# A change to a kernel

A Trainium2 kernel in raw Bass. Each change is traced through the code before it is run; then its result is given, and at the end why.

## The inputs

From the reference program:

~~~python
kernel_name = 'mk_vit_tower_cls_d1_tok_img768_r4_f1ec3d'
~~~

The reference program's inputs, by name, type and shape:

~~~text
x: float32 [64, 3, 96, 96]
cls_tok: float32 [1, 1, 192]
L0_tok_W: float32 [192, 768]
L0_tok_b: float32 [192]
L0_attn_qkv_w: float32 [576, 192]
L0_attn_qkv_b: float32 [576]
L0_attn_ln_g: float32 [192]
L0_attn_ln_b: float32 [192]
L0_ffn_f_know: float32 [128, 192, 128]
L0_ffn_r_know: float32 [128, 128, 192]
L0_ffn_W_fk: float32 [192, 64]
L0_ffn_b_fk: float32 [64]
L0_ffn_W_rk: float32 [192, 64]
L0_ffn_b_rk: float32 [64]
L0_ffn_emb_fk: float32 [128, 64]
L0_ffn_emb_rk: float32 [128, 64]
~~~

## The kernel

This version passes the check below. Parts that the changes do not touch are left out, as marked.

~~~python
import numpy as np
import concourse.bass as bass
from concourse import mybir
from contextlib import ExitStack
F32 = mybir.dt.float32
BF16 = mybir.dt.bfloat16
I32 = mybir.dt.int32
U32 = mybir.dt.uint32
ALU = mybir.AluOpType
ACT = mybir.ActivationFunctionType
AX = mybir.AxisListType
BATCH, CH, IMG, PATCH = 64, 3, 96, 16
HP = IMG // PATCH
TOK = HP * HP + 1
D = 192
DH = D // 2
HEADS, HD = 12, 16
HEADS_PER_QUAD = 4
QUADS = HEADS // HEADS_PER_QUAD
HALVES = 2
LN_EPS = 1e-5
BETA = 0.2
SCALE = HD ** -0.5
G_IMG = 8
GROUPS = BATCH // G_IMG
TILES = G_IMG // 2
SPAN = 64 + TOK
PAD = TOK + 2
SUB = G_IMG // 2 * CH * HP
LINE = PATCH * IMG
VG = 3
VGROUPS = HEADS // VG
VW = HD + 1
EXPERTS, RANK, DS, TOPK = 128, 128, 64, 4
TOKENS = BATCH * TOK
ROWS = 128
TTILES = -(-TOKENS // ROWS)
PTOK = TTILES * ROWS
LAST = TOKENS - (TTILES - 1) * ROWS
DONE = [TOKENS if g == GROUPS - 1 else (g + 1) * G_IMG * TOK for g in range(GROUPS)]
READY = [0] + [DONE[g] // ROWS for g in range(GROUPS - 1)] + [TTILES]
BATCHES = ((0, READY[4]), (READY[4], TTILES))
W = 64
SPREAD = max(hi - lo for lo, hi in BATCHES)
MAX_BLOCKS = (SPREAD * ROWS * TOPK + EXPERTS * (W - 1)) // W
SB = 2
RING = 4
BODY = SB * RING
OWNED = BODY * ROWS // W
STEPS = -(-MAX_BLOCKS // OWNED)
BLOCKS = STEPS * OWNED
SLOTS = BLOCKS * W
PHASES = ((0, 0), (0, 1), (1, 0), (1, 1))
DEPTH = (4, 3)
PAIRS = RING // 2
# ... lines 56 to 61 stand in the diff
CHUNK = 16
FREED = EXPERTS // 2
EARLY = FREED * 256 // (CHUNK * D)
TO_CHUNK = 404
def tiles_of(g):
    return list(range(READY[g - 1], READY[g])) if g >= 1 else []
def ring_order():
    uses = [("pixels", 0, u) for u in range(4)]
    uses += [("project", 0, n) for n in range(2)] + [("pixels", 1, u) for u in range(4)]
    for g in range(GROUPS):
        if g + 1 < GROUPS:
            uses += [("project", g + 1, n) for n in range(2)]
        uses += [("turned", t, 0) for t in tiles_of(g)]
        if g + 2 < GROUPS:
            uses += [("pixels", g + 2, u) for u in range(4)]
        uses += [("logits", t, 0) for t in tiles_of(g)]
    return {use: n for n, use in enumerate(uses)}
ZEROED = (3, 3, 4, 4)
RING_USE = ring_order()
SLOT_PARTS = {GROUPS - 2: (2, 1, 1, 1, 1, 1, 1, 1), GROUPS - 1: (2, 2, 2, 2, 1, 0, 0, 0)}
SCATTERED = (0, 1)
def tower(nc, x, cls_tok, tok_w, tok_b, qkv_w, qkv_b, ln_g, ln_b,
          f_know, r_know, w_fk, b_fk, w_rk, b_rk, emb_fk, emb_rk, out):
    ctx = ExitStack()
    with ctx:
        phase = [ctx]
        def sb(name, shape, dt=F32):
            return phase[0].enter_context(nc.sbuf_tensor(name, shape, dt))
        def sem(name):
            return ctx.enter_context(nc.semaphore(name))
        bank = [ctx.enter_context(nc.psum_tensor(f"bank{i}", [128, 512], F32)) for i in range(8)]
        h2_dram = nc.dram_tensor("h2_dram", [PTOK, D], F32, kind="Internal").ap()
        wide_dram = [nc.dram_tensor(f"wide_dram{b}", [SLOTS, D], F32, kind="Internal").ap() for b in range(2)]
        mid_dram = [nc.dram_tensor(f"mid_dram{b}", [SLOTS, RANK], F32, kind="Internal").ap() for b in range(2)]
        ident = sb("ident", [128, 128])
        ones = sb("ones", [128, 128])
        before = sb("before", [128, 128], BF16)
        after = sb("after", [128, 128], BF16)
        upto = sb("upto", [128, 128], BF16)
        ones_bf = sb("ones_bf", [128, 1], BF16)
        iota_n = sb("iota_n", [128, EXPERTS])
        iota_blk = sb("iota_blk", [128, BLOCKS])
        r_mat = sb("r_mat", [DH + 1, 2, 2 * EXPERTS])
        phase[0] = ExitStack()
        h2a = sb("h2a", [ROWS, BATCHES[0][1], D])
        phase[0].close()
        phase[0] = ExitStack()
        xs = [sb(f"xs{r}", [ROWS, SB, D]) for r in range(RING)]
        phase[0].close()
        phase[0] = ctx
        h2a_room = sb("h2a_room", [ROWS, BATCHES[0][1], D])
        h2b = sb("h2b", [ROWS, TTILES - BATCHES[0][1], D])
        mv2 = sb("mv2", [ROWS, TTILES, 2])
        rs2 = sb("rs2", [ROWS, TTILES])
        st2 = sb("st2", [ROWS, TTILES, 6])
        va2 = sb("va2", [ROWS, TTILES])
        rt2 = sb("rt2", [ROWS, TTILES])
        nb2 = sb("nb2", [ROWS, TTILES])
        idxf = sb("idxf", [ROWS, TTILES, 2, TOPK])
        wts = sb("wts", [ROWS, TTILES, 2, TOPK])
        slots = sb("slots", [ROWS, TTILES, 2 * TOPK], I32)
        owner = sb("owner", [1, 2, 2, BLOCKS], I32)
        last_i = sb("last_i", [1, STEPS], I32)
        need = sb("need", [1, STEPS], I32)
        step_has = sb("step_has", [1, 2, STEPS])
        steps_f = sb("steps_f", [1, 2])
# ... lines 128 to 158 left out
        x2b = sb("x2b", [ROWS, SPREAD, D])
        rank = []
        phase[0] = ExitStack()
        rank.append(sb("rank0", [ROWS, BATCHES[0][1], 2 * EXPERTS]))
        phase[0].close()
        phase[0] = ExitStack()
        os_pair = [sb(f"os_pair{i}", [ROWS, SB * ROWS // W, D]) for i in range(2)]
        xsT = [sb("xsT0", [128, SB * 256])]
        phase[0].close()
        phase[0] = ctx
        rank0_room = sb("rank0_room", [ROWS, BATCHES[0][1], 2 * EXPERTS])
# ... lines 170 to 184 left out
        xsT += [sb(f"xsT{i}", [128, SB * 256]) for i in range(1, RING)]
# ... lines 186 to 307 left out
        xb_ready = sem("xb_ready")
# ... lines 309 to 321 left out
        scattered = [sem(f"scattered{b}") for b in range(2)]
# ... lines 323 to 330 left out
        xs_loaded = [[sem(f"xs_loaded{p}_{r}") for r in range(RING)] for p in range(4)]
# ... lines 332 to 335 left out
        y_stored = [[sem(f"y_stored{p}_{r}") for r in range(RING)] for p in range(4)]
# ... lines 337 to 342 left out
        def each_step(engine, used, first, body, last=None):
# ... lines 344 to 357 left out
        def h2_tile(t):
            return h2a[:, t, :] if t < BATCHES[0][1] else h2b[:, t - BATCHES[0][1], :]
        def last_tile(t):
            return x2b[:, t, :] if t < BATCHES[0][1] else h2b[:, t - BATCHES[0][1], :]
# ... lines 362 to 368 left out
        def _(sp):
            sp.sem_inc(stored, 1)
            for p in range(4):
                for r in range(RING):
# ... lines 373 to 396 left out
            def zero_slots(g):
                for i, dram, width, groups in ((0, wide_dram[0], D, range(0, 3)), (1, wide_dram[1], D, range(3, 6)),
# ... lines 399 to 405 left out
            def store_group(g):
                sp.wait_ge(h2_ready, TILES * (g + 1))
                for a in range(2):
                    rows = h2_dram[bass.ds(g * G_IMG * TOK, G_IMG * TOK), :]
                    view = rows.rearrange("(t a n) d -> n t a d", a=2, n=TOK)
# ... lines 411 to 420 left out
            def reload(g):
# ... lines 422 to 425 left out
                first = BATCHES[0][1]
# ... lines 427 to 460 left out
            def load_rows(ph, s, r):
                layer, b = PHASES[ph]
                src, width = ((wide_dram[b], D), (mid_dram[b], RANK))[layer]
                rows = src[bass.ds((s * RING + r) * (SB * ROWS), SB * ROWS), :]
                sp.dma_start(xs[r][:, :, 0:width], rows.rearrange("(k p) d -> p k d", p=ROWS))\
                  .then_inc(xs_loaded[ph][r], 16)
            def load_r(n, landed):
                dst = matrices[:, n * CHUNK * D:(n + 1) * CHUNK * D].rearrange("p (n k) -> p n k", k=D)
                sp.dma_start(dst, r_view[:, n * CHUNK:(n + 1) * CHUNK, :]).then_inc(landed, 16)
            def expert_rows(ph, ahead):
                layer, b = PHASES[ph]
                out_width = (RANK, D)[layer]
                used = sp.value_load(steps_used[0:1, b, layer:layer + 1], min_val=MIN_STEPS, max_val=STEPS)
                def store(s, r, copied):
                    sp.wait_ge(y_copied[ph], copied)
                    rows = wide_dram[b][bass.ds(s * (RING * SB * ROWS) + r * (SB * ROWS), SB * ROWS), 0:out_width]
                    sp.dma_start(rows.rearrange("(k p) d -> p k d", p=W), os_rows(r)[:, :, 0:out_width])\
                      .then_inc(y_stored[ph][r], 16)
                def load_pair(s, q):
                    for r in (2 * q, 2 * q + 1):
                        sp.wait_ge(t_filled[ph], s * RING + (r + 1))
                        load_rows(ph, s, r)
                def store_pair(s, q, copied):
                    for r in (2 * q, 2 * q + 1):
                        store(s, r, copied + (r + 1))
                def next_rows(s):
                    load_pair(s, 0)
                    store_pair(s - 2, 1, s * RING)
                    load_pair(s, 1)
                    store_pair(s - 1, 0, s * RING + RING)
                load_pair(1, 0)
                load_pair(1, 1)
                store_pair(0, 0, 2 * RING)
                if ph == 1:
                    half = sp.value_load(half_used[0:1, 0:1], min_val=2, max_val=STEPS)
                    with sp.Fori(2, STEPS) as s, sp.If(s < half):
                        next_rows(s)
                    for n in range(EARLY):
                        with sp.If(half + n < used):
                            s = half + n
                            s.max_val = STEPS - 1
                            next_rows(s)
                        if n == 0:
                            sp.wait_ge(y_filled[ph], half * RING)
                        load_r(n, r_early)
                    with sp.Fori(EARLY, STEPS) as n, sp.If(half + n < used):
                        s = half + n
                        s.max_val = STEPS - 1
                        next_rows(s)
                else:
                    each_step(sp, used, 2, next_rows)
                if ahead:
                    ahead()
                def first_pair(q):
                    for r in (2 * q, 2 * q + 1) if ahead else ():
                        sp.wait_ge(t_filled[ph], used * RING + (r + 1))
                        load_rows(ph + 1, 0, r)
                first_pair(0)
                store_pair(used - 2, 1, used * RING)
                first_pair(1)
                store_pair(used - 1, 0, used * RING + RING)
                store_pair(used - 1, 1, used * RING + RING)
            def expert_end(ph):
                layer, b = PHASES[ph]
                used = sp.value_load(steps_used[0:1, b, layer:layer + 1], min_val=MIN_STEPS, max_val=STEPS)
                for r in range(RING):
                    sp.wait_ge(y_stored[ph][r], used * 16 + 1)
                    if ph < 3:
                        sp.sem_inc(y_stored[ph + 1][r], 1)
                sp.sem_inc(experts_done[ph], 1)
            def rows_of_second():
                sp.wait_ge(scattered[1], 64 * (BATCHES[1][1] - BATCHES[1][0]))
                sp.wait_ge(plan_ev[1], 4)
            def mid_rows(b):
# ... lines 535 to 540 stand in the diff
            expert_rows(1, None)
            load_r(EARLY, r_late[0])
            expert_end(1)
            for n in range(1, EXPERTS // CHUNK - EARLY):
                load_r(EARLY + n, r_late[n])
            mid_rows(0)
            for r in range(RING):
                load_rows(2, 0, r)
            expert_rows(2, lambda: mid_rows(1))
            expert_end(2)
            expert_rows(3, None)
            expert_end(3)
            for t in range(TTILES):
                n = ROWS if t < TTILES - 1 else LAST
                sp.wait_ge(rows_ready, t + 1)
                sp.dma_start(out[t * ROWS:t * ROWS + n, :], last_tile(t)[0:n]).then_inc(rows_out, 16)
            sp.wait_ge(rows_out, 16 * TTILES)
        @block.gpsimd
        def _(pool):
            step = [0]
            def link(ins):
                step[0] += 1
                ins.then_inc(pool_step, 1)
                pool.wait_ge(pool_step, step[0])
            pool.memset(zeros[:], 0.0).then_inc(consts, 1)
            link(pool.memset(ident[:], 0.0))
            link(pool.affine_select(out=ident[:], in_=ident[:], compare_op=ALU.not_equal, fill=1.0,
                                    base=0, pattern=[[-1, 128]], channel_multiplier=1))
            link(pool.iota(part_i[:], pattern=[[0, 1]], base=0, channel_multiplier=1))
            pool.memset(ones[:], 1.0).then_inc(consts, 1)
            def head_masks():
                link(pool.memset(head_mask[:], 1.0))
                link(pool.affine_select(out=head_mask[:], in_=head_mask[:], compare_op=ALU.is_ge, fill=0.0,
                                        base=0, pattern=[[-TOK, VG], [0, VW]], channel_multiplier=1))
                pool.affine_select(out=head_mask[:], in_=head_mask[:], compare_op=ALU.is_ge, fill=0.0,
                                   base=TOK - 1, pattern=[[TOK, VG], [0, VW]], channel_multiplier=-1)\
                    .then_inc(consts, 1)
            def routing_constants():
                link(pool.memset(before[:], 1.0))
                link(pool.affine_select(out=before[:], in_=before[:], compare_op=ALU.is_gt, fill=0.0,
                                        base=0, pattern=[[1, 128]], channel_multiplier=-1))
                link(pool.memset(after[:], 1.0))
                link(pool.affine_select(out=after[:], in_=after[:], compare_op=ALU.is_ge, fill=0.0,
                                        base=0, pattern=[[-1, 128]], channel_multiplier=1))
                link(pool.memset(upto[:], 1.0))
                link(pool.affine_select(out=upto[:], in_=upto[:], compare_op=ALU.is_ge, fill=0.0,
                                        base=0, pattern=[[1, 128]], channel_multiplier=-1))
                link(pool.iota(iota_n[:], pattern=[[1, EXPERTS]], base=0, channel_multiplier=0,
                               allow_small_or_imprecise_dtypes=True))
                link(pool.iota(iota_blk[:], pattern=[[1, BLOCKS]], base=0, channel_multiplier=0,
                               allow_small_or_imprecise_dtypes=True))
                pool.memset(ones_bf[:], 1.0).then_inc(consts, 1)
            def regroup(g1, s):
                pool.wait_ge(lines_loaded[s], 16 * (g1 + 1))
                take(pool)
                if not (isinstance(g1, int) and g1 == 0):
                    pool.wait_ge(ring_filled, RING_USE["pixels", g1 - 1, 2 * s + 1] + 1)
                    take(pool)
                for half in range(HALVES):
                    w = LINE // HALVES
                    src = lines[s][:, half * w:(half + 1) * w].rearrange("q (r w c) -> q w r c", r=8, c=PATCH)
                    dst = patches[s][:, half].rearrange("q w (r c) -> q w r c", c=PATCH)
                    last = pool.tensor_copy(dst, src)
                last.then_inc(patches_ready, 1)
            def sums(g, k):
                n = QUADS * G_IMG
# ... lines 607 to 649 left out
            def scatter_x2(b, t):
                if t == BATCHES[b][0]:
                    pool.wait_ge(zeroed[b], 16 * 3)
                pool.wait_ge(slot_ready, t + 1)
                if b == 1:
                    pool.wait_ge(xb_ready, t - BATCHES[1][0] + 1)
                take(pool)
                for e in range(TOPK):
                    pool.indirect_dma_start(wide_dram[b], bass.IndirectOffsetOnAxis(ap=slots[:, t, e:e + 1], axis=0),
                                            x2b[:, t - BATCHES[b][0], :], None)\
                        .then_inc(scattered[b], 16)
            for g in range(GROUPS - 1):
                if g == GROUPS - 2:
                    for t in SCATTERED:
                        scatter_x2(0, t)
                    pool.wait_ge(scattered[0], 64 * len(SCATTERED))
                group(g, min(3, GROUPS - 1 - g))
            def gather(layer, b, t):
                i = t % 2
                for e in range(TOPK):
                    k = layer * TOPK + e
                    pool.indirect_dma_start(gat[i][:, e, :], None, wide_dram[b],
# ... lines 672 to 680 left out
            for b, (lo, hi) in enumerate(BATCHES):
# ... lines 682 to 692 left out
            for b, (lo, hi) in enumerate(BATCHES):
# ... lines 694 to 701 left out
            for b, (lo, hi) in enumerate(BATCHES):
# ... lines 703 to 710 left out
        def _(pe):
            pe.sem_inc(p_transposed, 2)
            for p in range(4):
                pe.sem_inc(t_filled[p], RING)
# ... lines 715 to 882 left out
            def route_transpose(t):
# ... lines 884 to 886 left out
                src = x2b[:, t, :] if t < BATCHES[0][1] else x2t[t % 3][:]
# ... lines 888 to 898 left out
            def ranks(t, mat, done):
                first = t in (BATCHES[0][0], BATCHES[1][0])
# ... lines 901 to 904 left out
            def ranks_before(t):
                pe.wait_ge(hot_ready, t + 1)
                if t == BATCHES[1][0]:
# ... lines 908 to 925 left out
            def attention(g):
# ... lines 927 to 930 left out
                planned = bool(old) and old[-1] + 1 == BATCHES[0][1]
# ... lines 932 to 954 left out
                if n_old > 2:
                    ranks_before(old[2])
                turn(g, 3)
                attend(g, 2)
                if n_old > 2:
                    ranks_after(old[2])
                if more > 0:
                    project(g + 1, 2)
                attend(g, 3)
                for t in ts:
                    route_transpose(t)
                if more > 1:
                    for s in range(2):
                        to_pixels(g + 2, s)
                if planned:
                    plan(0, 0)
                for t in ts:
                    route_logits(t)
                if more > 1:
                    for j in range(TILES):
                        embed(g + 2, j, False)
                        if planned and j % 2 == 1:
                            plan(0, 1 + j // 2)
                if more > 0:
                    project_values(g + 1, more > 1)
            pe.wait_ge(consts, 2)
            for s in range(2):
                to_pixels(0, s)
            pe.wait_ge(tok_loaded, 16)
            token_weights()
            for j in (0, 1):
                embed(0, j, True)
            pe.wait_ge(qkv_loaded, 16)
            projection_weights()
            for j in (2, 3):
                embed(0, j, True)
            pe.wait_ge(w_loaded, 16 * 10)
            projection_biases()
            router_weights()
            turn_xn(0)
            pe.wait_ge(weights_ready, 1)
            for n in range(QUADS):
                project(0, n)
            for s in range(2):
                to_pixels(1, s)
            for j in range(TILES):
                embed(1, j, False)
                if j < 3:
                    router(j)
            project_values(0, True)
            for g in range(GROUPS):
                attention(g)
            pe.wait_ge(consts, 4)
            t0, t1, t2 = tiles_of(GROUPS - 1)
            e0, e1, e2 = tiles_of(GROUPS)
            pe.wait_ge(o_read, TILES * GROUPS + 1)
            pe.wait_ge(scores_read, TILES * GROUPS + 2)
            pe.wait_ge(ring_emptied, 2 + max(RING_USE.values()) + 1)
            ranks_before(t0)
            def end_transpose(t, half):
                pe.wait_ge(x2t_ready, t + 1)
                for j in range(2):
                    c = half * 256 + j * ROWS
                    last = pe.transpose(bank[7][0:DH, c:c + ROWS], x2t[t % 3][:, j * DH:(j + 1) * DH], ident[:])
                return last
            def end_logits(t, half):
# ... lines 1021 to 1027 stand in the diff
                elif k == 1:
                    ranks_after(t1)
                    ranks_before(t2)
                    end_transpose(e0, 0)
                    end_transpose(e1, 1).then_inc(end_filled, 1)
                elif k == 2:
                    pe.wait_ge(end_copied, 2)
                    end_transpose(e2, 0)
                    end_logits(e0, 1).then_inc(end_filled, 1)
                    ranks_after(t2)
                elif k == 3:
                    pe.wait_ge(end_copied, 4)
                    end_logits(e1, 0)
                    end_logits(e2, 1).then_inc(end_filled, 1)
                elif k == 4:
                    ranks_before(e0)
                elif k == 5:
                    ranks_after(e0)
                    ranks_before(e1)
                elif k == 6:
                    ranks_after(e1)
                    ranks_before(e2)
                elif k == 7:
# ... lines 1051 to 1056 stand in the diff
                kp = (DH, RANK)[layer]
                width = (RANK, D)[layer]
                used = pe.value_load(steps_used[0:1, b, layer:layer + 1], min_val=MIN_STEPS, max_val=STEPS)
                def transposed(s, r):
                    pe.wait_ge(xs_loaded[ph][r], 16 * (s + 1))
                    pe.wait_ge(t_copied[ph], s * RING + r + 1)
                    for k in range(SB):
                        for j in range(parts):
                            src = xs[r][:, k, j:D:2] if layer == 0 else xs[r][:, k, 0:RANK]
                            c = k * 256 + j * ROWS
                            last = pe.transpose(bank[r % 2][0:kp, c:c + ROWS], src, ident[:])
                    last.then_inc(t_filled[ph], 1)
                def products(s, r, starts):
                    pe.wait_ge(t_copied[ph], s * RING + r + 3)
                    pe.wait_ge(y_copied[ph], s * RING + (2 * RING + r + 1 - DEPTH[layer]))
                    first = 2 + 2 * ((s * RING + r) % 3)
                    for k in range(SB):
                        for half in range(2):
                            out_bank, n = (bank[Y_BANK[r]], 2 * k + half) if layer == 0 else (bank[first + k], half)
                            for j in range(parts):
                                c = k * 256 + j * ROWS + half * W
                                last = pe.matmul(
                                    out_bank[0:W, n * width:(n + 1) * width], xsT[r][0:kp, c:c + W],
                                    matrices[0:kp, bass.ds(starts[(r * SB + k) * 2 + half] + j * ROWS, width)],
                                    start=j == 0, stop=j == parts - 1)
                    last.then_inc(y_filled[ph], 1)
                pieces = [pe.value_load(need[0:1, s:s + 1], min_val=0, max_val=EXPERTS // CHUNK - 1)
                          for s in range(SHARED if ph == 0 else 0)]
                for n in range(WARM[ph]):
                    pe.matmul(bank[0][:, 0:ROWS], ident[:], ones[:], start=True, stop=True)
                if ph == 2:
                    pe.wait_ge(r_late[-1], 16)
                for r in range(2):
                    transposed(0, r)
                def owners(s):
                    _, values = nc.values_load_multi_w_load_instructions(
                        owner[0:1, b, layer, bass.ds(s * OWNED, OWNED)], engines=[mybir.EngineType.PE],
                        min_val=0, max_val=(EXPERTS - 1) * (256, D)[layer],
                        skip_runtime_bounds_check_because="owner is clamped to the experts where it is computed")
                    return values
                def step(s):
                    starts = owners(s)
                    if ph == 0 and s <= SHARED:
                        pe.wait_ge(f_ready, pieces[s] + 1 if s < SHARED else EXPERTS // CHUNK)
                    for q in range(PAIRS):
                        if q == 0:
                            for r in (2, 3):
                                transposed(s, r)
                        elif s + 1 < MIN_STEPS:
                            for r in (0, 1):
                                transposed(s + 1, r)
                        elif s + 1 < STEPS:
                            with pe.If(s + 1 < used):
                                for r in (0, 1):
# ... lines 1111 to 1118 stand in the diff
                    pe.wait_ge(plan_ev[0], 4)
                if ph == 1:
                    pe.wait_ge(plan_ev[1], 4)
                if ph == 2:
                    pe.wait_ge(r_early, 16 * EARLY)
                    for landed in r_late[:-1]:
                        pe.wait_ge(landed, 16)
                if ph == 3:
                    for i in range(2):
                        pe.wait_ge(mid_out[i], 64 * len(range(i, TTILES, 2)))
                experts(ph)
        @block.scalar
        def _(act):
            act.sem_inc(ring_emptied, 2)
            act.sem_inc(pT_copied, 1)
            act.sem_inc(y_copied[0], 2 * RING)
            for p in range(4):
                act.sem_inc(t_copied[p], 2)
            act.wait_ge(consts, 1)
            for a, n, w in ((pixT[:].rearrange("p a b c d -> p (a b c) d"), HALVES * CH * G_IMG, 64),
                            (qk_pad[0][:], 2 * QUADS * G_IMG, PAD), (qk_pad[1][:], 2 * QUADS * G_IMG, PAD)):
                act.activation(a, zeros[:, None, 0:w].to_broadcast([128, n, w]), ACT.Copy)\
                   .then_inc(cleared, 1)
            act.wait_ge(cleared, 3)
            def pixels(g1):
                for u in range(4):
                    s, half = divmod(u, 2)
                    n = RING_USE["pixels", g1, u]
                    act.wait_ge(ring_filled, n + 1)
                    if u == 0 and not (isinstance(g1, int) and g1 == 0):
                        act.wait_ge(patch_done, 2 * g1)
                    src = bank[n % 2][:, 0:HP * SUB].rearrange("p (k b n) -> p k b n", k=CH, b=4)
                    dst = pixT[:, half, :, s * 4:(s + 1) * 4, 1:TOK]
                    act.activation(dst, src, ACT.Copy).then_inc(ring_emptied, 1)
            def copy_xnT(g):
                for f in range(2):
                    act.wait_ge(xn_transposed, 2 * g + f + 1)
                    src = bank[2 + 3 * f][0:DH, :].rearrange("p (k a n) -> p k a n", k=2, a=4)[:, :, :, 0:TOK]
                    act.activation(xnT[:, :, 4 * f:4 * f + 4, :], src, ACT.Copy).then_inc(xnT_copied, 1)
            def replicate(g):
                act.wait_ge(xnT_copied, 2 * (g + 1))
                act.activation(xnT_rep[:], xnT[:].rearrange("p k (i o) n -> p (k i) o n", o=1)
                               .to_broadcast([DH, 2 * G_IMG, VG, TOK]), ACT.Copy).then_inc(rep_ready, 1)
            def pad(g, m, copies=(0, 1)):
                n = RING_USE["project", g, (5 - m) // 2]
                q = m // QUADS
                if m % 2 == 1 and copies[0] == 0:
                    act.wait_ge(ring_filled, n + 1)
                src = bank[n % 2][64 * (m % 2):64 * (m % 2) + 64, 0:G_IMG * TOK].rearrange("p (i n) -> p i n", n=TOK)
                for c in copies:
                    half = slice(64 * c, 64 * c + 64)
                    ins = act.activation(qk_pad[g % 2][half, m * G_IMG:(m + 1) * G_IMG, 1:1 + TOK], src, ACT.Identity,
                                         bias=qk_bias[half, m:m + 1], scale=qk_scale[half, q:q + 1])
                if copies[-1] == 0:
                    return
                if m == 3:
                    ins.then_inc(keys_padded, 1)
                elif m % 2 == 0:
                    ins.then_inc(ring_emptied, 1)
            def quads(g):
                act.wait_ge(cat_ready, 2 * g + 1)
                for hh in range(HEADS_PER_QUAD):
                    last = act.activation(k_quad[:, :, hh, :], qk_pad[g % 2][:, QUADS * G_IMG:, 1:1 + TOK],
                                          ACT.Copy, scale=head_rows[:, hh:hh + 1])
                last.then_inc(quad_ready, 1)
            def exps(g, j):
# ... lines 1185 to 1191 left out
            def route_x2(t):
                act.wait_ge(nb2_ready, READY.index(max(r for r in READY if r <= t)) + 1)
                if t < BATCHES[0][1]:
                    dst = x2b[:, t, :]
                else:
                    dst = x2t[t % 3][:]
                    if t >= BATCHES[0][1] + 3:
# ... lines 1199 to 1220 left out
                if t in READY[1:]:
                    act.wait_ge(wt_step, 4 * READY.index(t))
                for r in range(2):
                    act.activation(escr[:, r, :], logit[i][:, r, :], ACT.Exp, bias=nmax[i][:, r:r + 1],
                                   accum_out=zsum[:, i, r:r + 1])
                    last = act.activation(etop[:, i, r, :], top8[i][:, r, 0:TOPK], ACT.Exp,
                                          bias=nmax[i][:, r:r + 1])
                last.then_inc(exp_done, 1)
                act.wait_ge(exp_done, t + 1)
            def route_rank(t):
                b = int(t >= BATCHES[1][0])
                act.wait_ge(rank_filled, t + 1)
                act.activation(rank[b][:, t - BATCHES[b][0], :], bank[3][:, 0:256], ACT.Copy).then_inc(rank_copied, 1)
            def attention(g):
                more = GROUPS - 1 - g
                ts = tiles_of(g)
                old = tiles_of(g - 1)
                n_old = len(old)
                exps(g, 0)
                if n_old > 0:
                    route_rank(old[0])
                exps(g, 1)
                copy_pT(g, 0)
                copy_pT(g, 1)
                if more > 0:
                    copy_xnT(g + 1)
                exps(g, 2)
                if n_old > 1:
                    route_rank(old[1])
                for t in ts:
                    route_x2(t)
                if more > 0:
                    pad(g + 1, 5)
                copy_pT(g, 2)
                exps(g, 3)
                if more > 0:
                    pad(g + 1, 4)
                if n_old > 2:
                    route_rank(old[2])
                copy_pT(g, 3)
                if more > 0:
                    pad(g + 1, 3)
                    pad(g + 1, 2)
                if n_old > 2:
                    route_exp(old[2])
                for t in ts:
                    route_T(t)
                if more > 1:
                    pixels(g + 2)
                for t in ts:
                    route_logit(t)
                if more > 0:
                    replicate(g + 1)
                    quads(g + 1)
                for t in ts[0:2] if more > 0 else []:
                    route_exp(t)
            pixels(0)
            copy_xnT(0)
            act.wait_ge(weights_ready, 1)
            for m in (5, 4, 3, 2):
                pad(0, m)
            pixels(1)
            replicate(0)
            quads(0)
            for g in range(GROUPS):
                attention(g)
            t0, t1, t2 = tiles_of(GROUPS - 1)
# ... lines 1288 to 1297 stand in the diff
                                   bias=nb2[:, t:t + 1], scale=rs2[:, t:t + 1]).then_inc(xb_ready, 1)
            def end_T(t, half):
                act.activation(x2T[t % 3][0:DH].rearrange("p j n -> p (j n)"),
                               bank[7][0:DH, half * 256:(half + 1) * 256], ACT.Copy).then_inc(end_copied, 1)
            def end_logit(t, half):
# ... lines 1303 to 1309 stand in the diff
                        route_x2(t)
                    route_exp(t0)
                elif k == 1:
                    act.wait_ge(end_filled, 1)
                    end_T(e0, 0)
                    end_T(e1, 1)
                    route_rank(t2)
                    route_exp(t1)
                elif k == 2:
                    act.wait_ge(end_filled, 2)
                    end_T(e2, 0)
                    end_logit(e0, 1)
                    route_exp(t2)
                elif k == 3:
                    act.wait_ge(end_filled, 3)
# ... lines 1325 to 1330 stand in the diff
                    route_rank(e1)
                    second_rows(lo + 2, lo + 3)
                elif k == 6:
                    route_rank(e2)
                    second_rows(lo + 4, lo + 5)
                elif k == 7:
                    second_rows(lo + 6, lo + 7)
                elif k == 8:
                    second_rows(lo + 8)
                    route_exp(e0)
                elif k == 9:
                    second_rows(lo + 9)
# ... lines 1343 to 1348 stand in the diff
                kp = (DH, RANK)[layer]
                width = (RANK, D)[layer]
                used = act.value_load(steps_used[0:1, b, layer:layer + 1], min_val=MIN_STEPS, max_val=STEPS)
                def results(s, r):
                    act.wait_ge(y_filled[ph], s * RING + r + 1)
                    act.wait_ge(y_stored[ph][r], 16 * s + 1)
                    if layer == 0:
                        last = act.activation(os_rows(r)[:, :, 0:width],
                                              bank[Y_BANK[r]][0:W, :].rearrange("p (n w) -> p n w", w=width), ACT.Copy)
                    else:
                        first = 2 + 2 * ((s * RING + r) % 3)
                        for k in range(SB):
                            src = bank[first + k][0:W, 0:2 * width].rearrange("p (n w) -> p n w", w=width)
                            last = act.activation(os_rows(r)[:, 2 * k:2 * k + 2, :], src, ACT.Copy)
                    last.then_inc(y_copied[ph], 1)
# ... lines 1364 to 1371 stand in the diff
                            act.wait_ge(t_filled[ph], s * RING + (RING + r + 1))
                            src = bank[r % 2][0:kp, :].rearrange("p (k c) -> p k c", k=SB)[:, :, 0:parts * ROWS]
                            dst = xsT[r][0:kp, :].rearrange("p (k c) -> p k c", k=SB)[:, :, 0:parts * ROWS]
                            act.activation(dst, src, ACT.Copy).then_inc(t_copied[ph], 1)
                        if q > 0:
                            pair_results(s, q - 1)
                        elif s > 0:
                            pair_results(s - 1, PAIRS - 1)
                each_step(act, used, 0, step, lambda s: pair_results(s, PAIRS - 1))
                if ph < 3:
                    act.wait_ge(y_copied[ph], used * RING + 2 * RING)
                    act.sem_inc(y_copied[ph + 1], 2 * RING)
            act.wait_ge(plan_ev[0], 4)
            for ph in range(4):
                if ph == 1:
                    act.wait_ge(plan_ev[1], 4)
                experts(ph)
        @block.vector
        def _(dve):
            step = [0]
            def link(ins):
                step[0] += 1
                ins.then_inc(dve_step, 1)
                dve.wait_ge(dve_step, step[0])
            dve.sem_inc(scores_read, 2)
            dve.sem_inc(o_read, 1)
            dve.sem_inc(res_used, 1)
            def root_guess(y, a, steps):
                dve.tensor_scalar(y.bitcast(I32), a.bitcast(I32), -0.5, float(0x5f3759df), ALU.mult, ALU.add)\
                   .then_inc(steps, 1)
            def root_newton(y, a, t, steps, n, i):
                dve.wait_ge(steps, n + 3 * i + 1)
                dve.tensor_tensor(t, y, y, ALU.mult).then_inc(steps, 1)
                dve.wait_ge(steps, n + 3 * i + 2)
                dve.scalar_tensor_tensor(t, t, -0.5, a, ALU.mult, ALU.mult).then_inc(steps, 1)
                dve.wait_ge(steps, n + 3 * i + 3)
                dve.scalar_tensor_tensor(y, t, 1.5, y, ALU.add, ALU.mult).then_inc(steps, 1)
            ROOT = 10
            def inverse_root(y, a, t, steps, n):
                root_guess(y, a, steps)
                for i in range(3):
                    root_newton(y, a, t, steps, n, i)
                dve.wait_ge(steps, n + ROOT)
            dve.wait_ge(consts, 2)
            dve.tensor_scalar(part_b[:, 0:1], part_i[:], 6, 1, ALU.logical_shift_right, ALU.bitwise_and)
            link(dve.tensor_scalar(part_b[:, 1:2], part_i[:], 4, 3, ALU.logical_shift_right, ALU.bitwise_and))
            dve.tensor_copy(part_head[:], part_b[:, 1:2])
            link(dve.tensor_copy(neigh[:], part_b[:, 0:1]))
            for hh in range(HEADS_PER_QUAD):
                dve.tensor_scalar(head_rows[:, hh:hh + 1], part_head[:], float(hh), None, ALU.is_equal)
            link(dve.tensor_scalar(tmp_col[:], neigh[:], 0.0, SCALE * (1 + BETA), ALU.is_equal, ALU.mult))
            link(dve.scalar_tensor_tensor(qk_scale[:, 0:1], neigh[:], -SCALE * BETA, tmp_col[:], ALU.mult, ALU.add))
            link(dve.memset(qk_scale[:, 1:2], 1.0))
            fills = [0]
            fill_banks = [bank[(3, 4, 6, 7)[n % 4]] for n in range(15)] + [bank[3]] * 3
            def got():
                fills[0] += 1
                dve.wait_ge(setup_ps, fills[0])
                return fill_banks[fills[0] - 1]
            for b in (va, rr, rt):
                dve.memset(b[:], 1.0)
            for kt in range(CH * HALVES):
                b = got()
                dve.tensor_copy(tok_wT[:, kt, :], b[:, 0:D]).then_inc(setup_ev, 1)
            def projections():
                for c in range(6):
# ... lines 1438 to 1588 left out
            slot_parts = [(t, part) for t in range(*BATCHES[0]) for part in range(2)]
# ... lines 1590 to 1619 left out
            def attention(g, columns):
# ... lines 1621 to 1623 left out
                planned = bool(old) and old[-1] + 1 == BATCHES[0][1]
# ... lines 1625 to 1716 left out
            def plan(b, part):
                if part == 0:
                    dve.wait_ge(hot_used, BATCHES[b][1])
# ... lines 1720 to 1759 left out
            def slot(b, t, part):
                i = t % 2
                if part == 0:
                    dve.tensor_tensor(srank[:], rank[b][:, t - BATCHES[b][0], :], base_b[:], ALU.add).then_inc(slot_step, 1)
# ... lines 1764 to 1797 left out
            for t in range(*BATCHES[1]):
# ... lines 1799 to 1845 left out
~~~

## The check

Each version is built for the chip and then run in the instruction-level simulator with its race detector on. The run must end, and the outputs must be finite and agree with the reference within bounds. A version can fail by a data race, a semaphore race, a deadlock, NaN or inf, wrong values, a read of memory that it has not written, or a refusal by the build. The simulator fills memory that was never written with NaN and refuses most reads of bytes that still belong to an earlier tile.

## Change 1, to the kernel above

~~~diff
--- before.py
+++ after.py
@@ -56,6 +56,7 @@
 VALUE_BANK = (4, 6, 2, 5)
 WARM = (24, 0, 24, 16)
 SHARED = 3
+ROUTED = 11
 MIN_STEPS = -(-min(hi - lo for lo, hi in BATCHES) * ROWS * TOPK // (OWNED * W))
 assert MIN_STEPS > SHARED
 Y_BANK = (2, 4, 5, 6)
@@ -535,6 +536,9 @@
                 for i in range(2):
                     sp.wait_ge(mid_out[i], 64 * len(range(i, BATCHES[b][1], 2)))
             sp.wait_ge(plan_ev[0], 4)
+            sp.wait_ge(scattered[0], 64 * BATCHES[0][1])
+            for r in range(RING):
+                load_rows(0, 0, r)
             expert_rows(0, rows_of_second)
             expert_end(0)
             sp.dma_start(x2b[:, 0:BATCHES[0][1], :], h2_tiles[:, 0:BATCHES[0][1], :]).then_inc(h2x_loaded, 16)
@@ -1021,7 +1025,7 @@
                 c = half * 256
                 pe.matmul(bank[7][:, c:c + 256], x2T[t % 3][:, 0, :], r_mat[:, 0, :], start=True, stop=False)
                 return pe.matmul(bank[7][:, c:c + 256], x2T[t % 3][0:DH, 1, :], r_mat[0:DH, 1, :], start=False, stop=True)
-            def beside(k):
+            def ahead(k):
                 if k == 0:
                     ranks_after(t0)
                     ranks_before(t1)
@@ -1051,6 +1055,8 @@
                     ranks_after(e2)
                 elif k < 11:
                     plan(1, k - 8)
+            for k in range(ROUTED):
+                ahead(k)
             def experts(ph):
                 layer, b = PHASES[ph]
                 parts = (2, 1)[layer]
@@ -1111,8 +1117,6 @@
                                     transposed(s + 1, r)
                         for r in (2 * q, 2 * q + 1):
                             products(s, r, starts)
-                            if ph == 0 and s < SHARED:
-                                beside(s * RING + r)
                 each_step(pe, used, 0, step)
             for ph in range(4):
                 if ph == 0:
@@ -1288,10 +1292,6 @@
             e0, e1, e2 = tiles_of(GROUPS)
             lo, hi = BATCHES[1]
             route_rank(t0)
-            act.wait_ge(scattered[0], 64 * BATCHES[0][1])
-            for r in range(RING):
-                rows = wide_dram[0][r * (SB * ROWS):(r + 1) * (SB * ROWS), :]
-                act.dma_start(xs[r][:], rows.rearrange("(k p) d -> p k d", p=ROWS)).then_inc(xs_loaded[0][r], 16)
             def second_rows(*ts):
                 for t in ts:
                     act.activation(x2b[:, t - lo, :], h2_tile(t), ACT.Identity,
@@ -1303,7 +1303,7 @@
                 act.wait_ge(top_ready, 2 * t - 4)
                 act.activation(logit[t % 3][:].rearrange("p r n -> p (r n)"),
                                bank[7][:, half * 256:(half + 1) * 256], ACT.Copy).then_inc(end_copied, 1)
-            def beside(k):
+            def ahead(k):
                 if k == 0:
                     route_rank(t1)
                     for t in (e0, e1, e2):
@@ -1325,6 +1325,7 @@
                     end_logit(e1, 0)
                     end_logit(e2, 1)
                 elif k == 4:
+                    act.wait_ge(scattered[0], 64 * BATCHES[0][1])
                     route_rank(e0)
                     second_rows(lo, lo + 1)
                 elif k == 5:
@@ -1343,6 +1344,8 @@
                     route_exp(e1)
                 elif k == 10:
                     route_exp(e2)
+            for k in range(ROUTED):
+                ahead(k)
             def experts(ph):
                 layer, b = PHASES[ph]
                 parts = (2, 1)[layer]
@@ -1364,8 +1367,6 @@
                 def pair_results(s, q):
                     for r in (2 * q, 2 * q + 1):
                         results(s, r)
-                        if ph == 0 and s < SHARED:
-                            beside(s * RING + r)
                 def step(s):
                     for q in range(PAIRS):
                         for r in (2 * q, 2 * q + 1):
~~~

### Trace

**Step 1. The diff, hunk by hunk.**
- Constants: `ROUTED = 11` is added.
- SP: after `sp.wait_ge(plan_ev[0], 4)` come `sp.wait_ge(scattered[0], 64 * BATCHES[0][1])` and `load_rows(0, 0, r)` for four r. These touch `xs[r]`, `wide_dram[0]`, `xs_loaded[0][r]`.
- PE: `beside` becomes `ahead`, called for k = 0..10 before `experts` is defined. It touches banks 3 and 7 and the plan banks.
- PE: the `beside(s * RING + r)` call inside `step` goes.
- ACT: the `scattered[0]` wait and the four `act.dma_start(xs[r]...)` go.
- ACT: `beside` becomes `ahead`; at k == 4 a `scattered[0]` wait is added; the calls move in front of `experts`; the call in `pair_results` goes.

**Step 2. Sizes.** TOK = 37 and TOKENS = 2368, so TTILES = 19. A group has 296 rows, so READY = [0,2,4,6,9,11,13,16,19]. BATCHES = ((0,9),(9,19)). t0..t2 = 13,14,15 and e0..e2 = 16,17,18. The new wait value is 64 × 9 = 576, which is nine tiles × four scatters × 16.

**Step 3. Does 11 cover every piece?** The old calls ran k = 0..11 (SHARED 3 × RING 4). On PE, `elif k < 11: plan(1, k - 8)` ends at k = 10 with parts 0, 1, 2, the same three parts that `plan(0, 0)` and `plan(0, 1 + j // 2)` give batch 0. On ACT the last branch is `elif k == 10: route_exp(e2)`. The old k = 11 did nothing on either engine, so no piece is lost.

**Step 4. The moved loads.** `load_rows(0, 0, r)` takes PHASES[0] = (0, 0): source `wide_dram[0]`, width 192, rows r·256 to r·256+255, destination `xs[r][:, :, 0:192]`, increment 16 on `xs_loaded[0][r]`. That is byte for byte the removed transfer. The call form with s = 0 is already used in `load_rows(2, 0, r)`. PE waits `xs_loaded[ph][r] >= 16 * (s + 1)`: 16 for s = 0, 32 for s = 1.

Can two loads on one semaphore mix, since the Trainium skill's DMA page warns that two DMAs in flight can fill each other's count? SP's s = 1 load first waits `t_filled[0] >= RING + r + 1`, that is 5 for r = 0. PE starts it at 4 and reaches 5 only after transposing s = 0, which itself followed the full 16. The increments stay apart.

**Step 5. xs lies over h2a.** `h2a` is 9·192·4 = 6912 B; four `xs` take 6144 B at the same start. Could SP overwrite h2a while it is still read? ACT's `route_x2(t)` for t < 9 reads it into `x2b`, and Pool scatters that tile from `x2b` only after `slot_ready`, which follows that tile's route and rank. With all 576 counts in, those reads are behind. The statistics precede `nb2_ready`, on which `route_x2` waits. The later readers in `second_rows` use `h2_tile(t)` with t >= 9, hence `h2b`. The old ACT loads stood behind the same single wait, so the same set is ordered.

The source rows hold scattered data and zeros. Pool waits `zeroed[0]` before its first scatter, so the 576 count stands after the zero stores as well.

**Step 6. ACT and x2b.** The removed wait protected `second_rows`, which writes `x2b[:, t - lo, :]`, bytes the batch 0 scatters read. Which k below 4 write x2b? k = 0 runs `route_x2` for 16, 17, 18, whose destination is `x2t[t % 3]`. k = 1..3 write `x2T`, `logit`, `rank[1]`, `escr`, `zsum` and `etop`. The first `second_rows` is at k = 4, after the new wait in that branch. Every `second_rows` write to x2b is behind 576.

**Step 7. rank0 under os_pair and xsT[0].** rank0 is 9·256·4 = 9216 B and the overlay is 6144 + 2048 = 8192 B. The DVE reads `rank[0]` in `slot(0, ...)`. ACT writes `xsT[0]` and `os_rows` only in `experts`, now after k = 4 and its wait. `route_rank(t1)`, `route_rank(t2)` and later ones have b = 1 and go to `rank[1]`. The slot parts 9 + 9 = 18 finish batch 0 within attention, before the last scatters. No overlap is left open.

**Step 8. PE lost an indirect order.** Formerly `transposed(0, r)` held PE until the loads, hence until scatter 0, ahead of `ranks_after(t0)`. Does bank 3 or 7 need that? Before `ranks_before(t0)` PE waits `o_read >= 33`, `scores_read >= 34` and the final `ring_emptied`, covering attention's PSUM readers. `ranks_before` waits `hot_ready` itself, and ACT's rank copy signals `rank_copied`. Bank 7 is written by `end_transpose`, gated by `x2t_ready`, with `end_copied >= 2` and `>= 4` gating the reuses. The bodies of `ranks_after` and PE's `plan` are left out; `plan(0, ...)` was read on the DVE in group 5, ahead of the DVE's last `o_read` in its FIFO.

**Step 9. Deadlock between the two chains.** PE k = 0: `ranks_after(t0)`, `ranks_before(t1)`. ACT `route_rank(t0)` follows, then k = 0 `route_rank(t1)`, filled by PE's k = 0. PE k = 1 goes on to `end_transpose(e0, 0)`, which waits `x2t_ready >= 17`, given by ACT's `route_x2(16)` straight after `route_rank(t1)`. PE then raises `end_filled` to 1; ACT k = 1 copies twice, `end_copied` = 2; PE k = 2 passes. ACT k = 2 raises it to 4, PE k = 3 passes. At k = 4..7 ranks of 16, 17, 18 alternate in the same order. None of these waits names `y_filled`, `xs_loaded`, `t_copied` or `y_stored`, so routing needs nothing from the experts.

ACT at k = 4 waits on Pool's batch 0 scatters. The old code waited there straight after `route_rank(t0)`, so they need no later ACT piece. Pool's batch 1 scatters need `xb_ready`, from k = 4 on.

**Step 10. SP order.** SP now blocks on 576 before `expert_rows(0, ...)`. Its next action there was a wait on `t_filled[0] >= 5`, which already needed the loaded rows and hence 576. Nothing useful is delayed into a cycle. `rows_of_second` waits `scattered[1]` and `plan_ev[1]`, produced by work now placed earlier. Group stores and reloads sit in left-out lines; the printed calls after this point are only expert and output work.

**Step 11. PSUM in the experts.** In phase 0 products use banks 2, 4, 5, 6 and transposes 0, 1, as before; banks 3 and 7 first serve products in phase 1, behind `plan_ev[1]` on both PE and ACT. Overlap with leftover DVE plan reads is no greater than when the work was interleaved.

**Step 12. Python.** `ahead` is local to each engine function, and SP's parameter of that name is separate. Every `beside` call printed is removed with its definition. The loop variable `k` is assigned locally in printed helpers that use it.

**Step 13. Weighing.** The change costs overlap, but every count meets its producer. The riskiest new access is SP's write of `xs` over `h2a`, closed by `sp.wait_ge(scattered[0], 64 * BATCHES[0][1])`; next is `second_rows` into x2b, closed by the wait at k == 4. What remains uncertain is left-out DVE and Pool code. A pass is forecast.

Verdict before the run: it passes the check (chance of passing: 88 in 100).

### Result

The version passed the check.

## Why change 1 passed

A near version failed with a data race:

~~~text
RaceCondition: Single-core race (core 0)
WRITE(x2b) without proper synchronization with prior op READ(x2b) that updates scattered0 to 192, but this WRITE only waited on scattered0 >= 128. The prior op is SDMA packets on SWDGE queue 0 (qPoolDynamic) engines 0,1,2,3,4,5,6,7,8,9,10,11,12,13,14,15 (#11 on engine 0).
Prior Instruction I-2295 :  PL DMACopy out=[dt.float32@wide_dram0_set:[[192, 13312], [1, 192]]] in=[dt.float32@x2b_set+384:[[1920, 128], [1, 192]], dt.int32@slots_set+19:[[152, 128], [1, 1]], R[Pool_last_index_2293]] queue=qPoolDynamic mode=Copy oob_is_err=True cce_op=AluOpType.bypass single_packet=False ant_dge_precooked=False  update:S[scattered0]+=16
[cut]
~~~

From that version to this one:

~~~diff
--- before.py
+++ after.py
@@ -1326,4 +1326,5 @@
                     end_logit(e2, 1)
                 elif k == 4:
+                    act.wait_ge(scattered[0], 64 * BATCHES[0][1])
                     route_rank(e0)
                     second_rows(lo, lo + 1)
~~~

The order most easily lost is the one between batch 0's scatters and the batch 1 rows, since both use `x2b`. Pool's indirect DMAs read `x2b[:, t - BATCHES[b][0], :]`. ACT's `second_rows` later writes `x2b[:, t - lo, :]`. The old ACT wait for `scattered[0]` went out with the four loads. SP's new wait does not order ACT's `second_rows`. The line `act.wait_ge(scattered[0], 64 * BATCHES[0][1])` in `elif k == 4` puts ACT behind 9 × 64 = 576, before every `second_rows` call.

The near version lacks exactly that line. Its message names a read at `x2b_set+384`, which is tile 2 (2 × 192), with `slots_set+19` = 2 × 8 + 3, tile 2's fourth scatter. That is the 12th DMA, hence 192. The write is likely `second_rows(lo + 2, lo + 3)` at k = 5; the message does not print it. The 128 it had is likely inherited from Pool's `pool.wait_ge(scattered[0], 64 * len(SCATTERED))`, which covers tiles 0 and 1 only.

The deciding rule comes from the Trainium skill's DMA page: only the full semaphore count shows that a DMA has finished. The message applies it to this read and write. In the kernel before the change, the removed ACT wait gave the same cover.

On a chip. No chip run of this version is shown, and a pass in the simulator leaves that open.

The trace in hindsight. The forecast was right. Step 6 decided it: no piece below k = 4 writes batch 1 rows into `x2b`, and the wait precedes the first `second_rows`.

Step 11 is false in "banks 3 and 7 first serve products in phase 1": `PHASES[1]` is (0, 1), layer 0, so phase 1 still uses `Y_BANK`, banks 2, 4, 5 and 6. Banks 3 and 7 first serve products in phase 2.

Steps 5, 7 and 8 leaned on left-out lines for the statistics, the signalling of `slot_ready`, and the bodies of `ranks_after` and `plan`. The pass settles those doubts for the simulator.

To carry over. When prefetch loads move to another engine and take their semaphore wait with them, list what else that wait protected on the old engine, here a later write into the scatters' source, and check that a full-count wait still stands before it.
